# A change to a kernel

A Trainium2 kernel in Tile for eight cores. Each change is traced through the code before it is run; then its result is given, and at the end why.

## The inputs

From the reference program:

~~~python
kernel_name = 'mk_adj_resnorm_d4_adj_512_45ee3c'
~~~

The reference program's inputs, by name, type and shape, before any split over the cores:

~~~text
x: bfloat16 [2708, 512]
adj: bfloat16 [2708, 2708]
L0_gnn_W: bfloat16 [512, 512]
L0_gnn_b: bfloat16 [512]
L1_gnn_W: bfloat16 [512, 512]
L1_gnn_b: bfloat16 [512]
L2_gnn_W_stack: bfloat16 [2, 512, 1024]
L3_gnn_W: bfloat16 [8, 512, 64]
L3_gnn_b: bfloat16 [8, 64]
~~~

## The kernel

This version passes the check below.

~~~python
from concourse import bass, mybir
from concourse.replica_groups import get_cc_xor_peer_info
BF = mybir.dt.bfloat16
F32 = mybir.dt.float32
OP = mybir.AluOpType
ACT = mybir.ActivationFunctionType
AX = mybir.AxisListType
ET = mybir.EngineType
NN = 2708
D = 512
R8 = 8
Q = 113
QP = 114
QM = 112
NS = 7
NT = 3
NO = Q * NT
NP = NO * R8
GROUPS = [list(range(8))]
STARTS = [max(339 * r - 4, 0) for r in range(R8)]
ROWS = "R p f -> S p R f"
def input_shard_spec():
    return {}
def kernel(tc, ins, outs):
    nc = tc.nc
    x_d, a_d = ins["x"], ins["adj"]
    out = outs[0]
    pid = nc.sync.partition_id()
    start = nc.s_assert_within(pid * 339 - 4 + ((8 - pid) >> 3) * 4, 0, 2369)
    with (
        tc.sbuf_pool(name="sb", bufs=1) as sb,
        tc.psum_pool(name="ps", bufs=8) as ps,
        tc.manual_schedule(engines={ET.PE, ET.Pool, ET.DVE, ET.Activation, ET.SP}),
    ):
        uid = [0]
        def nm_(p):
            uid[0] += 1
            return "%s_%d" % (p, uid[0])
        def bank(shape, dt=F32):
            return ps.tile(shape, dt, tag="b", name=nm_("bk"))
        def S(shape, dt=BF, tag=None, name="t"):
            n = nm_(name)
            return sb.tile(shape, dt, tag=tag or n, name=n)
        def blk(b, n):
            return b[:, 0:n * QP].rearrange("p (a b) -> p a b", a=n)[:, :, 0:Q]
        w1n = S([128, 4, D], tag="bigC2")
        nc.scalar.dma_start(out=w1n[:], in_=ins["L1_gnn_W"][:, :].rearrange("(c p) o -> p c o", p=128))
        anat = [S([Q, NP], tag=tg) for tg in ("p0", "p1", "bigC0")]
        for rt in range(NT):
            nc.gpsimd.memset(anat[rt][:, 335:339], 0.0)
        xtail = S([128, D])
        nc.gpsimd.memset(xtail[:], 0.0)
        xs = [S([128, NS, D], tag="bigA%d" % t) for t in range(NT)]
        xhi = x_d[335:NN, :].rearrange("(r t q) f -> t r q f", r=7, t=NT)
        xlo = x_d[0:NO, :].rearrange("(t q) f -> t q f", t=NT)
        def load_a(rt):
            nc.sync.dma_start(out=anat[rt][:, 339:NP], in_=a_d[bass.ds(start + Q * rt, Q), 335:NN])
            nc.sync.dma_start(out=anat[rt][:, 0:335], in_=a_d[bass.ds(start + Q * rt, Q), 0:335])
        def load_x(t):
            nc.sync.dma_start(
                out=xs[t][16:128, :, :].rearrange("p s f -> p (s f)"),
                in_=xhi[t, :, 0:QM, :].rearrange("r (a s) f -> r a (s f)", a=16))
            nc.sync.dma_start(
                out=xs[t][0:16, :, :].rearrange("a s f -> a (s f)"),
                in_=xlo[t, 0:QM, :].rearrange("(a s) f -> a (s f)", a=16))
        load_a(0)
        load_a(1)
        load_x(0)
        load_a(2)
        load_x(1)
        load_x(2)
        for t in range(NT):
            nc.sync.dma_start(out=xtail[t * 8 + 1:t * 8 + 8, :], in_=xhi[t, :, QM, :])
            nc.sync.dma_start(out=xtail[t * 8:t * 8 + 1, :], in_=xlo[t, QM:Q, :])
        xown = S([Q, NT, D])
        nc.sync.dma_start(
            out=xown[:], in_=x_d[bass.ds(start, NO), :].rearrange("(t q) f -> q t f", q=Q))
        w0 = S([128, 4, D])
        nc.sync.dma_start(out=w0[:], in_=ins["L0_gnn_W"][:, :].rearrange("(c p) o -> p c o", p=128))
        b0, b1, b3 = S([Q, D]), S([Q, D]), S([Q, D])
        nc.sync.dma_start(out=b0[:], in_=ins["L0_gnn_b"][:].partition_broadcast(Q))
        wh = [S([128, 4, D]) for l in range(2)]
        wsl = S([64, 2, D])
        for l in range(2):
            src = ins["L2_gnn_W_stack"][l, :, :]
            nc.sync.dma_start(out=wh[l][:], in_=src[:, 0:D].rearrange("(c p) o -> p c o", p=128))
            nc.sync.dma_start(out=wsl[:, l, :], in_=src[bass.ds(pid * 64, 64), D:2 * D])
        w3 = S([128, 4, 8, 64])
        for h in range(8):
            nc.sync.dma_start(
                out=w3[:, :, h, :], in_=ins["L3_gnn_W"][h, :, :].rearrange("(c p) e -> p c e", p=128))
        nc.sync.dma_start(out=b1[:], in_=ins["L1_gnn_b"][:].partition_broadcast(Q))
        nc.sync.dma_start(
            out=b3[:], in_=ins["L3_gnn_b"][:, :].rearrange("h e -> (h e)").partition_broadcast(Q))
        nc.scalar.preload_act_table_set("natural_log_exp_and_others")
        ident = S([128, 128])
        nc.gpsimd.memset(ident[:], 1.0)
        nc.gpsimd.affine_select(
            out=ident[:], in_=ident[:], compare_op=OP.is_equal, fill=0.0, base=0,
            pattern=[[-1, 128]], channel_multiplier=1,
        )
        eps = S([128, 2], F32)
        nc.gpsimd.memset(eps[:, 0:1], 1e-5)
        nc.gpsimd.memset(eps[:, 1:2], 1e-8)
        atail = S([128, NT, Q])
        nc.gpsimd.memset(atail[:], 0.0)
        ptl = S([128, NT, Q])
        nc.gpsimd.memset(ptl[:], 0.0)
        tails = [S([128, D]) for _ in range(4)]
        for tl in tails:
            nc.gpsimd.memset(tl[:], 0.0)
        def wT(dst, src):
            for c in range(4):
                b = bank([128, 1024], BF)
                for o in range(4):
                    nc.tensor.transpose(b[:, o * 128:(o + 1) * 128], src[:, o, c * 128:(c + 1) * 128], ident[:])
                if c % 2:
                    nc.vector.tensor_copy(dst[:, c, :], b[:, 0:512])
                else:
                    nc.scalar.copy(dst[:, c, :], b[:, 0:512])
        w1T = S([128, 4, D])
        wT(w1T, w1n)
        at = [S([128, NS, NT, Q]) for t in range(NT)]
        deg, degm, dinv, rsum, dis, dg = (S([Q, NT], F32) for _ in range(6))
        rpart = S([Q, NT, 4], F32)
        diag = S([Q, NT, Q])
        junks = S([Q, 4, NP], tag="gt")
        aps, apts = {}, {}
        def permute(rt):
            av = anat[rt][:].rearrange("p (r t q) -> p t r q", r=R8, t=NT)
            aps[rt] = S([Q, NT, NS, R8, 16], tag="pT%d" % rt)
            apts[rt] = S([Q, NT, R8], tag="apt%d" % rt)
            for t in range(NT):
                src = av[:, t, :, 0:QM].rearrange("p r (a s) -> p r a s", a=16)
                dst = aps[rt][:, t, :, :, :].rearrange("p s r a -> p r a s")
                if t == 1:
                    nc.vector.tensor_scalar(
                        out=dst, in0=src, scalar1=1.0, scalar2=None, op0=OP.mult, op1=OP.add,
                        accum_out=rpart[:, rt, t:t + 1])
                else:
                    nc.scalar.activation(
                        out=dst, in_=src, func=ACT.Copy, accum_out=rpart[:, rt, t:t + 1])
            nc.vector.tensor_scalar(
                out=apts[rt][:], in0=av[:, :, :, QM], scalar1=1.0, scalar2=None, op0=OP.mult, op1=OP.add,
                accum_out=rpart[:, rt, 3:4])
        def transpose_a(rt):
            for t in range(NT):
                b = bank([128, 1024], BF)
                for s in range(NS):
                    nc.tensor.transpose(
                        b[:, s * QP:s * QP + Q], aps[rt][:, t, s, :, :].rearrange("p r a -> p (r a)"), ident[:Q, :Q])
                if t == 2:
                    nc.tensor.transpose(
                        b[:24, NS * QP:NS * QP + Q], apts[rt][:].rearrange("p t r -> p (t r)"), ident[:Q, :Q])
                    nc.vector.tensor_copy(atail[:24, rt, :], b[:24, NS * QP:NS * QP + Q])
                nc.vector.tensor_copy(at[t][:, :, rt, :], blk(b, NS))
        def degrees(rt):
            c = slice(rt, rt + 1)
            nc.vector.tensor_scalar(
                out=junks[:, rt, :], in0=anat[rt][:], scalar1=0.0, scalar2=None,
                op0=OP.not_equal, op1=OP.add, accum_out=deg[:, c])
            nc.vector.tensor_scalar(out=degm[:, c], in0=deg[:, c], scalar1=1.0, scalar2=None, op0=OP.max)
            nc.vector.tensor_scalar(out=dg[:, c], in0=degm[:, c], scalar1=1.0, scalar2=None, op0=OP.add)
            nc.vector.tensor_scalar(
                out=diag[:, rt, :], in0=ident[:Q, :Q], scalar1=dg[:, c], scalar2=None, op0=OP.mult)
            nc.vector.reciprocal(dinv[:, c], degm[:, c])
            nc.vector.tensor_reduce(out=rsum[:, c], in_=rpart[:, rt, :], axis=AX.X, op=OP.add)
        def agg(acc, rt, xk, xtl, ak, atl, t, s0=0, s1=NS, first=False, last=False):
            if t == NT:
                s0, s1 = 0, 1
            for s in range(s0, s1):
                for f in range(4):
                    fs = slice(f * 128, (f + 1) * 128)
                    lhsT = xk[t][:, s, fs] if t < NT else xtl[:, fs]
                    rhs = ak[t][:, s, rt, :] if t < NT else atl[:, rt, :]
                    nc.tensor.matmul(
                        acc[:, f * Q:(f + 1) * Q], lhsT=lhsT, rhs=rhs,
                        start=(first and s == 0 and f == 0), stop=(last and f == 3),
                        skip_group_check=True)
        def evac(acc, rt):
            g = S([128, 4, Q], tag="aggT%d" % rt)
            nc.scalar.copy(g[:].rearrange("p a b -> p (a b)"), acc[:, 0:4 * Q])
            return g
        def proj(g, w):
            p = bank([Q, 512])
            for f in range(4):
                nc.tensor.matmul(p[:], lhsT=g[:, f, :], rhs=w[:, f, :], start=(f == 0), stop=(f == 3))
            return p
        st = S([Q, NT, 6], F32)
        mv = S([Q, NT, 2], F32)
        rs = S([Q, NT], F32)
        def ln_stats(y, rt):
            nc.vector.bn_stats(out=st[:, rt, :], in_=y)
            nc.vector.bn_aggr(out=mv[:, rt, :], in_=st[:, rt, :])
        def rstd(rt):
            nc.scalar.activation(out=rs[:, rt:rt + 1], in_=mv[:, rt, 1:2], func=ACT.Ln, bias=eps[:Q, 0:1])
            nc.scalar.activation(out=rs[:, rt:rt + 1], in_=rs[:, rt:rt + 1], func=ACT.Exp, scale=-0.5)
        def norm(o, y, rt, sc=None, eng=None):
            (eng or nc.vector).tensor_scalar(
                out=o, in0=y, scalar1=mv[:, rt, 0:1],
                scalar2=(rs[:, rt:rt + 1] if sc is None else sc),
                op0=OP.subtract, op1=OP.mult)
        def ytile(rt):
            return S([Q, D], F32, tag="y%d" % rt)
        def res(which):
            return [S([Q, D], F32, tag="%s%d" % (which, rt)) for rt in range(NT)]
        def big(which):
            return [S([128, NS, D], tag="big%s%d" % (which, t)) for t in range(NT)]
        def bigT():
            return S([128, NT, R8, 4, Q], tag="gt")
        def xrow(rt):
            return S([Q, D], tag="xr%d" % rt)
        def make_xT(xr, rt):
            b = bank([128, 1024], BF)
            for f in range(4):
                nc.tensor.transpose(b[:, f * QP:f * QP + Q], xr[:, f * 128:(f + 1) * 128], ident[:Q, :Q])
            o = S([128, 4, Q], tag="xTo%d" % rt)
            nc.scalar.copy(o[:], blk(b, 4))
            return o
        def send_rows(cc, g, tl, xr, rt, sem):
            n = cc.remote_dma_broadcast_einops(
                g[rt][:], xr[0:QM, :], remote_sem=sem, repeat="R (a s) f -> S (R a) s f", sizes=dict(a=16))
            n += cc.remote_dma_broadcast_einops(
                tl[rt * 8:(rt + 1) * 8, :], xr[QM:Q, :], remote_sem=sem, repeat="R p f -> S (R p) f")
            return n
        def share_row(cc, g, tl, xr, rt, sem):
            n = send_rows(cc, g, tl, xr, rt, sem)
            cc.wait_inc(sem, n, acquire=[g[rt][:], tl[rt * 8:(rt + 1) * 8, :]])
        def send_T(cc, gT, xT, rt, sem):
            return cc.remote_dma_broadcast_einops(
                gT[:, rt, :, :, :].rearrange("p r f q -> p r (f q)"), xT[:].rearrange("p f q -> p (f q)"),
                remote_sem=sem, repeat=ROWS)
        a0 = (xs, xtail, at, atail)
        accs = {}
        def fin0(rt):
            agg(accs[rt], rt, *a0, NT)
            for f in range(4):
                nc.tensor.matmul(
                    accs[rt][:, f * Q:(f + 1) * Q], lhsT=xown[:, rt, f * 128:(f + 1) * 128],
                    rhs=diag[:, rt, :], start=False, stop=(f == 3), skip_group_check=True)
            return evac(accs[rt], rt)
        g1 = big("B")
        x1 = res("ra")
        sc1 = S([Q, NT], F32)
        mfull = S([128, 2, 4, R8, 64])
        cm = tc.collective(replica_groups=GROUPS, shared_outs=[g[:] for g in g1] + [tails[0][:], mfull[:]], sems=4)
        cc = cm.__enter__()
        inc = []
        ys = []
        ys = {}
        def post0(rt, p):
            y = ys[rt] = ytile(rt)
            nc.vector.scalar_tensor_tensor(
                out=y[:], in0=p[:], scalar=dinv[:, rt:rt + 1], in1=b0[:], op0=OP.mult, op1=OP.add)
            nc.vector.scalar_tensor_tensor(
                out=y[:], in0=y[:], scalar=0.0, in1=xown[:, rt, :], op0=OP.max, op1=OP.add)
            ln_stats(y[:], rt)
        def post0b(rt):
            rstd(rt)
            nc.vector.tensor_tensor(out=sc1[:, rt:rt + 1], in0=rs[:, rt:rt + 1], in1=dis[:, rt:rt + 1], op=OP.mult)
            xr = xrow(rt)
            norm(xr[:], ys[rt][:], rt, sc1[:, rt:rt + 1])
            share_row(cc, g1, tails[0], xr, rt, cc.sems[rt])
        permute(0)
        permute(1)
        transpose_a(0)
        transpose_a(1)
        permute(2)
        degrees(0)
        for rt in range(2):
            accs[rt] = bank([128, 512])
            agg(accs[rt], rt, *a0, 0, first=True)
        transpose_a(2)
        degrees(1)
        degrees(2)
        nc.scalar.activation(out=dis[:], in_=rsum[:], func=ACT.Ln, bias=eps[:Q, 1:2])
        nc.scalar.activation(out=dis[:], in_=dis[:], func=ACT.Exp, scale=-0.5)
        agg(accs[0], 0, *a0, 1)
        agg(accs[1], 1, *a0, 1)
        agg(accs[0], 0, *a0, 2)
        e0 = fin0(0)
        agg(accs[1], 1, *a0, 2, 0, 4)
        post0(0, proj(e0, w0))
        agg(accs[1], 1, *a0, 2, 4, NS)
        e1 = fin0(1)
        post0b(0)
        accs[2] = bank([128, 512])
        agg(accs[2], 2, *a0, 0, 0, 4, first=True)
        post0(1, proj(e1, w0))
        agg(accs[2], 2, *a0, 0, 4, NS)
        post0b(1)
        stg = [S([128, 4, D], tag="bigC%d" % l) for l in range(2)]
        msl = S([128, 2, 4, 64])
        wsT = [S([128, 4, 64]) for l in range(2)]
        def prep(l):
            wT(stg[l], wh[l])
            b = bank([128, 1024], BF)
            for e in range(4):
                nc.tensor.transpose(b[:, e * 64:(e + 1) * 64], wsl[:, l, e * 128:(e + 1) * 128], ident[:64, :64])
            nc.scalar.copy(wsT[l][:].rearrange("p a b -> p (a b)"), b[:, 0:256])
        agg(accs[2], 2, *a0, 1)
        prep(0)
        agg(accs[2], 2, *a0, 2, 0, 4)
        prep(1)
        agg(accs[2], 2, *a0, 2, 4, NS)
        e2 = fin0(2)
        for l in range(2):
            b = bank([128, 512])
            for f in range(4):
                for e in range(4):
                    nc.tensor.matmul(
                        b[:, f * 64:(f + 1) * 64], lhsT=stg[l][:, e, f * 128:(f + 1) * 128], rhs=wsT[l][:, e, :],
                        start=(f == 0 and e == 0), stop=(f == 3 and e == 3), skip_group_check=True)
            nc.scalar.copy(msl[:, l, :, :].rearrange("p a b -> p (a b)"), b[:, 0:256])
        incm = cc.remote_dma_broadcast_einops(
            mfull[:].rearrange("p l f r o -> p (l f) r o"), msl[:].rearrange("p l f o -> p (l f) o"),
            remote_sem=cc.sems[3], repeat="R p b o -> S p b R o")
        cc.wait_inc(cc.sems[3], incm, acquire=[mfull[:]])
        post0(2, proj(e2, w0))
        post0b(2)
        cm.__exit__(None, None, None)
        for rt in range(NT):
            norm(x1[rt][:], ys[rt][:], rt, eng=nc.gpsimd)
            nc.gpsimd.tensor_tensor(out=x1[rt][:], in0=x1[rt][:], in1=b1[:], op=OP.add)
        def conv(args, w, post, postb, mid=lambda i: None):
            acc = [bank([128, 512]) for _ in range(NT)]
            for rt in range(NT):
                agg(acc[rt], rt, *args, 0, first=True)
            agg(acc[0], 0, *args, 1)
            agg(acc[1], 1, *args, 1)
            agg(acc[0], 0, *args, 2)
            agg(acc[0], 0, *args, NT, last=True)
            e = evac(acc[0], 0)
            agg(acc[1], 1, *args, 2, 0, 4)
            post(0, proj(e, w))
            agg(acc[1], 1, *args, 2, 4, NS)
            agg(acc[1], 1, *args, NT, last=True)
            e = evac(acc[1], 1)
            postb(0)
            agg(acc[2], 2, *args, 1, 0, 4)
            post(1, proj(e, w))
            agg(acc[2], 2, *args, 1, 4, NS)
            mid(0)
            postb(1)
            agg(acc[2], 2, *args, 2)
            agg(acc[2], 2, *args, NT, last=True)
            e = evac(acc[2], 2)
            mid(1)
            post(2, proj(e, w))
            mid(2)
            postb(2)
        def qproj(l, xT, rt):
            q = S([128, 4, Q], tag="qT%d" % rt)
            b = bank([128, 512])
            for o in range(4):
                for f in range(4):
                    nc.tensor.matmul(
                        b[:, o * Q:(o + 1) * Q],
                        lhsT=mfull[:, l, f, 2 * o:2 * o + 2, :].rearrange("p r o -> p (r o)"), rhs=xT[:, f, :],
                        start=(f == 0 and o == 0), stop=(f == 3 and o == 3), skip_group_check=True)
            nc.scalar.copy(q[:].rearrange("p a b -> p (a b)"), b[:, 0:4 * Q])
            return q
        g2, g2T = big("C"), bigT()
        x2 = res("rb")
        xTo, qT, xrs, ys, inc, incT = {}, {}, {}, {}, [], []
        cm = tc.collective(
            replica_groups=GROUPS, shared_outs=[g[:] for g in g2] + [g2T[:]] + [tails[1][:]], sems=2 * NT)
        cc = cm.__enter__()
        def post1(rt, p):
            y = ys[rt] = ytile(rt)
            nc.vector.scalar_tensor_tensor(
                out=y[:], in0=p[:], scalar=dis[:, rt:rt + 1], in1=x1[rt][:], op0=OP.mult, op1=OP.add)
            ln_stats(y[:], rt)
        def post1b(rt):
            rstd(rt)
            xrs[rt] = xrow(rt)
            norm(xrs[rt][:], ys[rt][:], rt)
        def share_T(rt):
            xTo[rt] = make_xT(xrs[rt], rt)
            n = send_T(cc, gT_next, xTo[rt], rt, cc.sems[rt])
            cc.wait_inc(cc.sems[rt], n, acquire=[gT_next[:, rt, :, :, :]])
        gT_next = g2T
        def mid1(i):
            if i < 2:
                share_T(i)
            if i > 0:
                qT[i - 1] = qproj(0, xTo[i - 1], i - 1)
            if i == 1:
                share_row(cc, g2, tails[1], xrs[0], 0, cc.sems[NT])
        conv((g1, tails[0], at, atail), w1T, post1, post1b, mid1)
        def late1():
            share_T(2)
            qT[2] = qproj(0, xTo[2], 2)
            for rt in range(1, NT):
                share_row(cc, g2, tails[1], xrs[rt], rt, cc.sems[NT + rt])
            cm.__exit__(None, None, None)
            for rt in range(NT):
                norm(x2[rt][:], ys[rt][:], rt, eng=nc.gpsimd)
        def gat(g, tl, gT, qT, w, p2tag, post, postb, late, late_at, mid=lambda i: None):
            pT = [S([128, NS, NT, Q], tag="pT%d" % t) for t in range(NT)]
            rinv = S([Q, NT], F32)
            nb = [S([Q, 10], F32, tag="nb%d" % rt) for rt in range(NT)]
            s6 = [S([Q, NT, 2], F32, tag="s6_%d" % rt) for rt in range(NT)]
            sw = [S([Q, NT, 2], F32, tag="sw_%d" % rt) for rt in range(NT)]
            cf = [S([Q, NT], F32, tag="cf%d" % rt) for rt in range(NT)]
            ps_ = [S([Q, NP], tag=tg) for tg in ("p0", "p1", p2tag)]
            def scores(rt, t):
                bs = []
                for h in range(2):
                    b = bank([Q, 512])
                    n = 4 - h
                    last = t == NT - 1 and h == 1
                    for f in range(4):
                        rhs = gT[:, t, :, f, 0:QM].rearrange("p r (a s) -> p s r a", a=16)[:, 4 * h:4 * h + n]
                        nc.tensor.matmul(
                            b[:, 0:128 * n].rearrange("p (s r a) -> p s r a", s=n, a=16), lhsT=qT[rt][:, f, :],
                            rhs=rhs, start=(f == 0), stop=(f == 3 and not last), skip_group_check=True)
                    if last:
                        for f in range(4):
                            nc.tensor.matmul(
                                b[:, 384:408].rearrange("p (t r) -> p t r", t=NT), lhsT=qT[rt][:, f, :],
                                rhs=gT[:, :, :, f, QM], start=False, stop=(f == 3), skip_group_check=True)
                        nc.vector.memset(b[:, 15:272:128], -1e30)
                        nc.vector.memset(b[:, 400:401], -1e30)
                    w_ = (408 if last else 384) if h else 512
                    k = 3 * t + 1 + h
                    nc.vector.tensor_reduce(
                        out=nb[rt][:, k:k + 1], in_=b[:, 0:w_], axis=AX.X, op=OP.max, negate=True)
                    bs.append((b, w_))
                lo = 3 * t if t else 1
                nm = nb[rt][:, 3 * t + 3:3 * t + 4]
                nc.vector.tensor_reduce(out=nm, in_=nb[rt][:, lo:3 * t + 3], axis=AX.X, op=OP.min)
                if t == NT - 1:
                    nc.scalar.activation(
                        out=cf[rt][:], in_=nb[rt][:, 3:10:3], func=ACT.Exp, scale=-1.0, bias=nm)
                    for u in range(NT - 1):
                        pv = ps_[rt][:, 896 * u:896 * u + 896]
                        nc.vector.tensor_scalar(
                            out=pv, in0=pv, scalar1=cf[rt][:, u:u + 1], scalar2=None, op0=OP.mult)
                for h in range(2):
                    b, w_ = bs[h]
                    c0 = 896 * t + 512 * h
                    nc.scalar.activation(
                        out=ps_[rt][:, c0:c0 + w_], in_=b[:, 0:w_], func=ACT.Exp,
                        bias=nm, accum_out=s6[rt][:, t, h:h + 1])
            def sums(rt):
                nc.vector.tensor_tensor(
                    out=sw[rt][:], in0=s6[rt][:], in1=cf[rt][:].unsqueeze(2).to_broadcast([Q, NT, 2]), op=OP.mult)
                nc.vector.tensor_reduce(out=rinv[:, rt:rt + 1], in_=sw[rt][:], axis=AX.XY, op=OP.add)
                nc.vector.reciprocal(rinv[:, rt:rt + 1], rinv[:, rt:rt + 1])
            def ptrans(rt):
                p = ps_[rt]
                for t in range(NT):
                    b = bank([128, 1024], BF)
                    for s in range(NS):
                        nc.tensor.transpose(
                            b[:, s * QP:s * QP + Q], p[:, 896 * t + 128 * s:896 * t + 128 * s + 128], ident[:Q, :Q])
                    if t == NT - 1:
                        nc.tensor.transpose(b[:24, NS * QP:NS * QP + Q], p[:, 2688:2712], ident[:Q, :Q])
                    nc.vector.tensor_tensor(
                        out=pT[t][:, :, rt, :], in0=blk(b, NS), in1=at[t][:, :, rt, :], op=OP.mult)
                    if t == NT - 1:
                        nc.vector.tensor_tensor(
                            out=ptl[:24, rt, :], in0=b[:24, NS * QP:NS * QP + Q], in1=atail[:24, rt, :], op=OP.mult)
            args = (g, tl, pT, ptl)
            for k, (rt, t) in enumerate(((0, 0), (1, 0), (2, 0), (0, 1), (1, 1), (0, 2), (1, 2), (2, 1))):
                scores(rt, t)
                if k == late_at:
                    late()
            ptrans(0)
            scores(2, 2)
            ptrans(1)
            acc = bank([128, 512])
            for t in range(NT):
                agg(acc, 0, *args, t, first=(t == 0))
            agg(acc, 0, *args, NT, last=True)
            e = evac(acc, 0)
            ptrans(2)
            for rt in range(NT):
                sums(rt)
            post(0, proj(e, w), rinv)
            acc = bank([128, 512])
            agg(acc, 1, *args, 0, first=True)
            postb(0)
            agg(acc, 1, *args, 1)
            mid(0)
            agg(acc, 1, *args, 2)
            agg(acc, 1, *args, NT, last=True)
            e = evac(acc, 1)
            acc = bank([128, 512])
            agg(acc, 2, *args, 0, first=True)
            post(1, proj(e, w), rinv)
            agg(acc, 2, *args, 1)
            postb(1)
            mid(1)
            agg(acc, 2, *args, 2)
            agg(acc, 2, *args, NT, last=True)
            e = evac(acc, 2)
            mid(2)
            post(2, proj(e, w), rinv)
            postb(2)
        g3 = big("A")
        qT2 = {}
        cm2 = [None]
        def post2(rt, p, rinv):
            y = ytile(rt)
            nc.vector.scalar_tensor_tensor(
                out=y[:], in0=p[:], scalar=rinv[:, rt:rt + 1], in1=x2[rt][:], op0=OP.mult, op1=OP.add)
            xrs[rt] = S([Q, D], tag="xz%d" % rt)
            nc.vector.scalar_tensor_tensor(
                out=xrs[rt][:], in0=y[:], scalar=0.01, in1=y[:], op0=OP.mult, op1=OP.max)
        def mid2(i):
            nonlocal cc, gT_next
            if i == 0:
                gT_next = bigT()
                cm2[0] = tc.collective(
                    replica_groups=GROUPS, shared_outs=[g[:] for g in g3] + [gT_next[:]] + [tails[2][:]], sems=2 * NT)
                cc = cm2[0].__enter__()
            if i < 2:
                share_T(i)
                share_row(cc, g3, tails[2], xrs[i], i, cc.sems[NT + i])
            if i > 0:
                qT2[i - 1] = qproj(1, xTo[i - 1], i - 1)
        gat(g2, tails[1], g2T, qT, wh[0], "bigB0", post2, lambda rt: None, late1, 1, mid2)
        qT2[1] = qproj(1, xTo[1], 1)
        def late2():
            share_T(2)
            share_row(cc, g3, tails[2], xrs[2], 2, cc.sems[NT + 2])
            qT2[2] = qproj(1, xTo[2], 2)
            cm2[0].__exit__(None, None, None)
        x3 = res("ra")
        ys3 = {}
        state = {}
        z1 = dict(xrs)
        def post3(rt, p, rinv):
            y = ys3[rt] = ytile(rt)
            nc.vector.scalar_tensor_tensor(
                out=y[:], in0=p[:], scalar=rinv[:, rt:rt + 1], in1=z1[rt][:], op0=OP.mult, op1=OP.add)
            nc.vector.scalar_tensor_tensor(
                out=y[:], in0=y[:], scalar=0.01, in1=y[:], op0=OP.mult, op1=OP.max)
            nc.vector.tensor_tensor(out=y[:], in0=y[:], in1=x2[rt][:], op=OP.add)
            ln_stats(y[:], rt)
        def post3b(rt):
            if rt == 0:
                state["g4"] = big("B")
                state["cm"] = tc.collective(
                    replica_groups=GROUPS, shared_outs=[g[:] for g in state["g4"]] + [tails[3][:]], sems=NT)
                state["cc"] = state["cm"].__enter__()
            c, g4 = state["cc"], state["g4"]
            rstd(rt)
            xr = xrow(rt)
            norm(xr[:], ys3[rt][:], rt)
            share_row(c, g4, tails[3], xr, rt, c.sems[rt])
        gat(g3, tails[2], gT_next, qT2, wh[1], "bigC0", post3, post3b, late2, 0)
        state["cm"].__exit__(None, None, None)
        for rt in range(NT):
            norm(x3[rt][:], ys3[rt][:], rt, eng=nc.gpsimd)
            nc.gpsimd.tensor_tensor(out=x3[rt][:], in0=x3[rt][:], in1=b3[:], op=OP.add)
        g5 = [S([Q, R8, D], tag="bigC%d" % t) for t in range(NT)]
        cm5 = tc.collective(replica_groups=GROUPS, shared_outs=[g[:] for g in g5], sems=NT)
        cc = cm5.__enter__()
        def post4(rt, p):
            y = ys[rt] = ytile(rt)
            nc.vector.tensor_tensor(out=y[:], in0=p[:], in1=x3[rt][:], op=OP.add)
            ln_stats(y[:], rt)
        def post4b(rt):
            rstd(rt)
            xrs[rt] = xrow(rt)
            norm(xrs[rt][:], ys[rt][:], rt)
        conv((state["g4"], tails[3], at, atail), w3[:].rearrange("p c h e -> p c (h e)"), post4, post4b)
        for arm in tc.SwitchCoreId([ET.Pool, ET.SP]):
            lg = arm.logical
            if lg % 8:
                to = get_cc_xor_peer_info(lg, lg % 8, node_id_4=arm.node_id_4)
                for t in range(NT):
                    cc.remote_dma(
                        g5[t][:, lg % 8, :], xrs[t][:], remote_sem=cc.sems[t], pid=to.peer_pid,
                        routing_id=to.peer_routing_id, dma_engine_mask=to.peer_dma_mask)
            else:
                n = sum(
                    bin(get_cc_xor_peer_info(lg + r, r, node_id_4=arm.node_id_4).peer_dma_mask).count("1")
                    for r in range(1, R8))
                cc.wait_entry_barrier(synchronizes=[g[:] for g in g5])
                for t in range(NT):
                    cc.wait_inc(cc.sems[t], n, acquire=[g5[t][:]])
                for t in range(NT):
                    k = Q - 4 if t == NT - 1 else Q
                    nc.sync.dma_start(out=out[Q * t:Q * t + k, :], in_=xrs[t][:k, :])
                    nc.sync.dma_start(
                        out=out[335:NN, :].rearrange("(r t q) f -> t q r f", r=7, t=NT)[t, :, :, :],
                        in_=g5[t][:, 1:R8, :])
        cm5.__exit__(None, None, None)
~~~

## The check

Each version is built for the chip and then run in the instruction-level simulator with its race detector on. The run must end, and the outputs must be finite and agree with the reference within bounds. A version can fail by a data race, a semaphore race, a deadlock, NaN or inf, wrong values, a read of memory that it has not written, or a refusal by the build. The simulator fills memory that was never written with NaN and refuses most reads of bytes that still belong to an earlier tile. Tile gives a tile its slot at its first write; tiles of one tag take their slots in the order in which the code first writes them, while other ready work may be reordered; a deadlock over slots is found when the kernel is built. The race detector takes semaphore waits and drains, with what follows from them, as order. Queue order serves between TensorE's matmuls and transposes, except in the row-tile case below; on another engine it does not order a compute instruction's write after an earlier compute instruction's read, whatever the distance. It also counts as data races, when nothing orders them, two engines on one PSUM bank and 32-partition quadrant, reads included; two matmuls from different row tiles of one tiling mode into one bank and quadrant; and two Pool instructions in which different Q7 cores both read or both write the same 16 partitions, the cores being counted from each operand's start partition. A wait on an engine's compute instruction covers its earlier compute instructions. Most reads of SBUF or PSUM bytes last written under another tensor's name are refused, padding included.

## Change 1, to the kernel above

~~~diff
--- before.py
+++ after.py
@@ -43,6 +43,8 @@
             return sb.tile(shape, dt, tag=tag or n, name=n)
         def blk(b, n):
             return b[:, 0:n * QP].rearrange("p (a b) -> p a b", a=n)[:, :, 0:Q]
+        tails = [S([128, D]) for _ in range(4)]
+        nc.vector.memset(tails[0][:], 0.0)
         w1n = S([128, 4, D], tag="bigC2")
         nc.scalar.dma_start(out=w1n[:], in_=ins["L1_gnn_W"][:, :].rearrange("(c p) o -> p c o", p=128))
         anat = [S([Q, NP], tag=tg) for tg in ("p0", "p1", "bigC0")]
@@ -64,8 +66,8 @@
                 out=xs[t][0:16, :, :].rearrange("a s f -> a (s f)"),
                 in_=xlo[t, 0:QM, :].rearrange("(a s) f -> a (s f)", a=16))
         load_a(0)
+        load_x(0)
         load_a(1)
-        load_x(0)
         load_a(2)
         load_x(1)
         load_x(2)
@@ -106,9 +108,13 @@
         nc.gpsimd.memset(atail[:], 0.0)
         ptl = S([128, NT, Q])
         nc.gpsimd.memset(ptl[:], 0.0)
-        tails = [S([128, D]) for _ in range(4)]
-        for tl in tails:
+        for tl in tails[1:]:
             nc.gpsimd.memset(tl[:], 0.0)
+        warm = bank([128, 512])
+        for i in range(24):
+            nc.tensor.matmul(
+                warm[:], lhsT=tails[0][:, 0:128], rhs=tails[0][:], start=(i == 0), stop=(i == 23),
+                skip_group_check=True)
         def wT(dst, src):
             for c in range(4):
                 b = bank([128, 1024], BF)
@@ -179,12 +185,19 @@
                         skip_group_check=True)
         def evac(acc, rt):
             g = S([128, 4, Q], tag="aggT%d" % rt)
-            nc.scalar.copy(g[:].rearrange("p a b -> p (a b)"), acc[:, 0:4 * Q])
+            if rt < NT - 1:
+                nc.scalar.copy(g[:].rearrange("p a b -> p (a b)"), acc[:, 0:4 * Q])
+            else:
+                nc.vector.tensor_copy(g[:, 0:2, :].rearrange("p a b -> p (a b)"), acc[:, 0:2 * Q])
+                nc.scalar.copy(g[:, 2:4, :].rearrange("p a b -> p (a b)"), acc[:, 2 * Q:4 * Q])
             return g
-        def proj(g, w):
-            p = bank([Q, 512])
+        def proj(g, w, p=None):
+            fresh = p is None
+            p = bank([Q, 512]) if fresh else p
             for f in range(4):
-                nc.tensor.matmul(p[:], lhsT=g[:, f, :], rhs=w[:, f, :], start=(f == 0), stop=(f == 3))
+                nc.tensor.matmul(
+                    p[:], lhsT=g[:, f, :], rhs=w[:, f, :], start=(fresh and f == 0), stop=(f == 3),
+                    skip_group_check=True)
             return p
         st = S([Q, NT, 6], F32)
         mv = S([Q, NT, 2], F32)
@@ -262,14 +275,15 @@
             norm(xr[:], ys[rt][:], rt, sc1[:, rt:rt + 1])
             share_row(cc, g1, tails[0], xr, rt, cc.sems[rt])
         permute(0)
+        transpose_a(0)
         permute(1)
-        transpose_a(0)
+        accs[0] = bank([128, 512])
+        agg(accs[0], 0, *a0, 0, first=True)
         transpose_a(1)
         permute(2)
         degrees(0)
-        for rt in range(2):
-            accs[rt] = bank([128, 512])
-            agg(accs[rt], rt, *a0, 0, first=True)
+        accs[1] = bank([128, 512])
+        agg(accs[1], 1, *a0, 0, first=True)
         transpose_a(2)
         degrees(1)
         degrees(2)
@@ -278,16 +292,17 @@
         agg(accs[0], 0, *a0, 1)
         agg(accs[1], 1, *a0, 1)
         agg(accs[0], 0, *a0, 2)
+        accs[2] = bank([128, 512])
+        agg(accs[2], 2, *a0, 0, first=True)
         e0 = fin0(0)
         agg(accs[1], 1, *a0, 2, 0, 4)
         post0(0, proj(e0, w0))
         agg(accs[1], 1, *a0, 2, 4, NS)
         e1 = fin0(1)
         post0b(0)
-        accs[2] = bank([128, 512])
-        agg(accs[2], 2, *a0, 0, 0, 4, first=True)
+        agg(accs[2], 2, *a0, 1, 0, 4)
         post0(1, proj(e1, w0))
-        agg(accs[2], 2, *a0, 0, 4, NS)
+        agg(accs[2], 2, *a0, 1, 4, NS)
         post0b(1)
         stg = [S([128, 4, D], tag="bigC%d" % l) for l in range(2)]
         msl = S([128, 2, 4, 64])
@@ -298,7 +313,6 @@
             for e in range(4):
                 nc.tensor.transpose(b[:, e * 64:(e + 1) * 64], wsl[:, l, e * 128:(e + 1) * 128], ident[:64, :64])
             nc.scalar.copy(wsT[l][:].rearrange("p a b -> p (a b)"), b[:, 0:256])
-        agg(accs[2], 2, *a0, 1)
         prep(0)
         agg(accs[2], 2, *a0, 2, 0, 4)
         prep(1)
@@ -322,7 +336,7 @@
         for rt in range(NT):
             norm(x1[rt][:], ys[rt][:], rt, eng=nc.gpsimd)
             nc.gpsimd.tensor_tensor(out=x1[rt][:], in0=x1[rt][:], in1=b1[:], op=OP.add)
-        def conv(args, w, post, postb, mid=lambda i: None):
+        def conv(args, w, post, postb, mid=lambda i: None, init=lambda rt: None):
             acc = [bank([128, 512]) for _ in range(NT)]
             for rt in range(NT):
                 agg(acc[rt], rt, *args, 0, first=True)
@@ -332,13 +346,13 @@
             agg(acc[0], 0, *args, NT, last=True)
             e = evac(acc[0], 0)
             agg(acc[1], 1, *args, 2, 0, 4)
-            post(0, proj(e, w))
+            post(0, proj(e, w, init(0)))
             agg(acc[1], 1, *args, 2, 4, NS)
             agg(acc[1], 1, *args, NT, last=True)
             e = evac(acc[1], 1)
             postb(0)
             agg(acc[2], 2, *args, 1, 0, 4)
-            post(1, proj(e, w))
+            post(1, proj(e, w, init(1)))
             agg(acc[2], 2, *args, 1, 4, NS)
             mid(0)
             postb(1)
@@ -346,7 +360,7 @@
             agg(acc[2], 2, *args, NT, last=True)
             e = evac(acc[2], 2)
             mid(1)
-            post(2, proj(e, w))
+            post(2, proj(e, w, init(2)))
             mid(2)
             postb(2)
         def qproj(l, xT, rt):
@@ -388,15 +402,17 @@
             if i == 1:
                 share_row(cc, g2, tails[1], xrs[0], 0, cc.sems[NT])
         conv((g1, tails[0], at, atail), w1T, post1, post1b, mid1)
-        def late1():
-            share_T(2)
+        def late1(k):
+            if k == 1:
+                share_T(2)
+                return
             qT[2] = qproj(0, xTo[2], 2)
             for rt in range(1, NT):
                 share_row(cc, g2, tails[1], xrs[rt], rt, cc.sems[NT + rt])
             cm.__exit__(None, None, None)
             for rt in range(NT):
                 norm(x2[rt][:], ys[rt][:], rt, eng=nc.gpsimd)
-        def gat(g, tl, gT, qT, w, p2tag, post, postb, late, late_at, mid=lambda i: None):
+        def gat(g, tl, gT, qT, w, p2tag, post, postb, late, mid=lambda i: None):
             pT = [S([128, NS, NT, Q], tag="pT%d" % t) for t in range(NT)]
             rinv = S([Q, NT], F32)
             nb = [S([Q, 10], F32, tag="nb%d" % rt) for rt in range(NT)]
@@ -463,10 +479,10 @@
                         nc.vector.tensor_tensor(
                             out=ptl[:24, rt, :], in0=b[:24, NS * QP:NS * QP + Q], in1=atail[:24, rt, :], op=OP.mult)
             args = (g, tl, pT, ptl)
-            for k, (rt, t) in enumerate(((0, 0), (1, 0), (2, 0), (0, 1), (1, 1), (0, 2), (1, 2), (2, 1))):
+            for k, (rt, t) in enumerate(((0, 0), (1, 0), (0, 1), (2, 0), (1, 1), (0, 2), (1, 2), (2, 1))):
                 scores(rt, t)
-                if k == late_at:
-                    late()
+                if k == 1 or k == 2:
+                    late(k)
             ptrans(0)
             scores(2, 2)
             ptrans(1)
@@ -521,14 +537,16 @@
                 share_row(cc, g3, tails[2], xrs[i], i, cc.sems[NT + i])
             if i > 0:
                 qT2[i - 1] = qproj(1, xTo[i - 1], i - 1)
-        gat(g2, tails[1], g2T, qT, wh[0], "bigB0", post2, lambda rt: None, late1, 1, mid2)
+        gat(g2, tails[1], g2T, qT, wh[0], "bigB0", post2, lambda rt: None, late1, mid2)
         qT2[1] = qproj(1, xTo[1], 1)
-        def late2():
-            share_T(2)
+        def late2(k):
+            if k == 1:
+                share_T(2)
+                return
             share_row(cc, g3, tails[2], xrs[2], 2, cc.sems[NT + 2])
             qT2[2] = qproj(1, xTo[2], 2)
             cm2[0].__exit__(None, None, None)
-        x3 = res("ra")
+        x3 = [S([Q, D], tag="xb%d" % rt) for rt in range(NT)]
         ys3 = {}
         state = {}
         z1 = dict(xrs)
@@ -551,23 +569,27 @@
             xr = xrow(rt)
             norm(xr[:], ys3[rt][:], rt)
             share_row(c, g4, tails[3], xr, rt, c.sems[rt])
-        gat(g3, tails[2], gT_next, qT2, wh[1], "bigC0", post3, post3b, late2, 0)
+        gat(g3, tails[2], gT_next, qT2, wh[1], "bigC0", post3, post3b, late2)
         state["cm"].__exit__(None, None, None)
         for rt in range(NT):
-            norm(x3[rt][:], ys3[rt][:], rt, eng=nc.gpsimd)
-            nc.gpsimd.tensor_tensor(out=x3[rt][:], in0=x3[rt][:], in1=b3[:], op=OP.add)
+            norm(ys3[rt][:], ys3[rt][:], rt, eng=nc.gpsimd)
+            nc.gpsimd.tensor_tensor(out=x3[rt][:], in0=ys3[rt][:], in1=b3[:], op=OP.add)
         g5 = [S([Q, R8, D], tag="bigC%d" % t) for t in range(NT)]
         cm5 = tc.collective(replica_groups=GROUPS, shared_outs=[g[:] for g in g5], sems=NT)
         cc = cm5.__enter__()
         def post4(rt, p):
-            y = ys[rt] = ytile(rt)
-            nc.vector.tensor_tensor(out=y[:], in0=p[:], in1=x3[rt][:], op=OP.add)
-            ln_stats(y[:], rt)
+            ys[rt] = p
+            ln_stats(p[:], rt)
+        def init4(rt):
+            p = bank([Q, 512])
+            nc.tensor.matmul(
+                p[:], lhsT=ident[:Q, :Q], rhs=x3[rt][:], start=True, stop=False, skip_group_check=True)
+            return p
         def post4b(rt):
             rstd(rt)
             xrs[rt] = xrow(rt)
             norm(xrs[rt][:], ys[rt][:], rt)
-        conv((state["g4"], tails[3], at, atail), w3[:].rearrange("p c h e -> p c (h e)"), post4, post4b)
+        conv((state["g4"], tails[3], at, atail), w3[:].rearrange("p c h e -> p c (h e)"), post4, post4b, init=init4)
         for arm in tc.SwitchCoreId([ET.Pool, ET.SP]):
             lg = arm.logical
             if lg % 8:
~~~

### Trace

**Step 1. The hunks in order.**
1. `tails` moves to the top; `tails[0]` is zeroed on VectorE.
2. `load_x(0)` goes before `load_a(1)`.
3. Pool zeroes `tails[1:]`; a new PSUM tile `warm` (tag "b") takes 24 matmuls on `tails[0]`.
4. `evac` splits the `rt == 2` copy between VectorE and ScalarE; `proj` may continue in a given bank.
5. `transpose_a(0)` and the `accs[0]` aggregation move ahead.
6. `accs[2]` starts earlier and its t=1 part is split.
7. `conv` gains `init`.
8. `late` is called with k=1 and k=2, and the score order becomes (0,0), (1,0), (0,1), (2,0).
9. `x3` becomes three bf16 tiles under new tags `xb0` to `xb2`; the Pool norm is in place in `ys3`.
10. `post4` leaves its sum in PSUM; `init4` adds `x3` through an identity matmul.

**Step 2. `tails` and `warm`.** Who writes the bytes that `warm` reads? `nc.vector.memset(tails[0][:], 0.0)` writes all 128×512 under the same tensor, before any matmul. The operands are bf16, K=128, M=128, N=512, which is one bank of fp32. Matmul i=0 has `start=True` and i=23 has `stop=True`. Nothing reads `warm`, so its slot frees after matmul 23. Remote rows land in `tails[0]` later, under the collective that lists it. Closed.

**Step 3. Load order and the first aggregation.** `agg(accs[0], 0, *a0, 0, first=True)` reads `at[0][:, s, 0, :]`, written by `transpose_a(0)`, and `xs[0]`, written by the two DMAs of `load_x(0)` (partitions 16–127 and 0–15, all 128 together). `transpose_a(0)` reads `aps[0]`, from `permute(0)`, now directly above. Could `transpose_a(1)` touch the same columns? It writes `at[t][:, :, 1, :]`, a different index. Closed.

**Step 4. PSUM slots in the first layer.** There are 8 slots. At the first write of `accs[2]`, `accs[0]` and `accs[1]` are live, and the transpose banks are drained by VectorE copies queued before. Next come p0 and p1: five live at most, and `prep` takes banks one at a time, each emptied by a ScalarE or VectorE copy. `accs[2]` runs t=0 whole, t=1 as 0–4 and 4–7, then t=2 as 0–4 and 4–7, then the tail and own rows. Every s of every t appears once, and `start` is true only at t=0, s=0, f=0. No cycle appears.

**Step 5. The split `evac`.** Both engines read one bank and all quadrants. The Trainium skill's PSUM page says that such a pair collides even for two reads. Tile serializes any same-bank pair of two engines within a tensor, and `acc` is one tensor. Columns 0–225 and 226–451 cover 4·113 = 452. No column is lost, and the order is kept.

**Step 6. `late` and the score order.** First `gat`: k=0 reads `qT[0]` and k=1 reads `qT[1]`, both made in `mid1`. After k=1, `share_T(2)` runs. k=2 is (0,1), which needs only `qT[0]`. After k=2, `qT[2]` is made. k=3 is (2,0), its first user. In the second `gat`, `qT2[1]` is made before the call and `qT2[2]` after k=2. For each rt, t still ascends: rt=0 at k=0,2,5; rt=1 at 1,4,6; rt=2 at 3,7 and after. `cm` closes inside `late(2)`, before `agg` reads `g`. Each `scores` call holds two banks, released by its own Exp reads. Holds.

**Step 7. `init4` and `post4`.** `ident[:Q,:Q]` and `x3` are bf16, and the contraction is 113 on both. `start=True` overwrites all of `p`; `proj` then has `fresh` false, so all four matmuls add. The result is x3 + g·w, as before but for rounding of x3 to bf16. `bn_stats` reads PSUM on VectorE with 512 columns, and `norm` has one PSUM tensor input and a bf16 SBUF output: legal. Bank p stays live until `postb`; three accs and at most two such banks fit in 8. The Pool ops touch only SBUF. In `conv` number one `init` returns None, so `fresh` is true.

**Step 8. Space.** Does the new tag fit? `x1 = res("ra")` still needs its 3×2048 bytes, so `xb0..2` add 3×1024 = 3072. Per partition, padded to 32 bytes:
- bigC0–2 (sized by `g5`, 8·512·2 = 8192): 24576. p0, p1 (5440 each): 10880. Sum 35456.
- xtail 1024, bigA 3×7168 = 21504, xown 3072, w0 4096, biases 3072: sum 68224.
- wh 8192, wsl 2048, w3 4096, ident 256, eps 32: sum 82848.
- atail and ptl 1408, tails 4096, w1T 4096, at 3×4768 = 14304: sum 106752.
- six degree tiles 192, rpart 64, diag 704, gt 21696: sum 129408.
- pT 3×5376 = 16128, apt 192, aggT 3×928 = 2784, st/mv/rs 160: sum 148672.
- y, ra, rb 3×6144 = 18432, bigB 21504, xr 3072, xTo 2784, sc1 32: sum 194496.
- mfull 8192, msl 1024, wsT 1024, qT 2784, xz 3072: sum 210592.
- two rinv 64, nb 192, s6, sw, cf 288: sum 211136.

The SBUF page of the Trainium skill gives 224 KiB less a 16 KiB descriptor scratch: 229376 − 16384 = 212992. The version before fits with 1856 to spare. After the change the total is 214208, which is 1216 over.

**Step 9. Does padding decide it?** Dropping every pad takes off about 892 bytes: 213316, still 324 over. Could a tag have shrunk? `ra` keeps fp32 for `x1`, `y` keeps fp32 for `post0` to `post3`, and the bigC size is still set by `g5`. No tag disappears, and every tag sits in one pool with `bufs=1`. Lifetimes do not merge different tags. The excess stands, if the limit is the stated one; the page writes it as approximate.

**Step 10. Weighing.** Order, banks and shapes close in steps 2 to 7. The one place left open is the three tiles `xb%d`, 3072 bytes where 1856 remain. A space refusal comes at the build, before any run, on every schedule. The forecast is that the build refuses the kernel for lack of SBUF; the margin is small, so some doubt remains over the exact limit.

Verdict before the run: the build refuses it (chance of passing: 36 in 100).

### Result

The version was refused by the build.

~~~text
ValueError: Not enough space for pool "sb" with 209.1875 kb per partition, max_allocated=0 in MemoryType.SB. There was 207.8740234375 kb per partition left
Pool allocated at kernel.py:39
~~~

## Trying a fix

Steps 8 and 9 found this fault: pool "sb" asks 209.1875 kb, which is exactly the 214208 bytes of step 8, against 207.8740234375 kb left, about 212863 bytes. The three tags `xb0` to `xb2` add 3072. A repair must return at least 1345 bytes; the dead `ra` slots can hold `x3`.

~~~diff
--- before.py
+++ after.py
@@ -547,5 +547,5 @@
             qT2[2] = qproj(1, xTo[2], 2)
             cm2[0].__exit__(None, None, None)
-        x3 = [S([Q, D], tag="xb%d" % rt) for rt in range(NT)]
+        x3 = [S([Q, D], tag="ra%d" % rt) for rt in range(NT)]
         ys3 = {}
         state = {}
~~~

The total falls by 3072 to 211136 bytes, 206.1875 kb, some 1727 bytes under the limit. `x1` has its last read in `post1`, long before Pool first writes `x3`, so the slots are free, and `x3` stays bf16 for `init4`. The new risk is what the refusal hid: the PSUM slots, the split `evac`, the `late` order and the rounding of `x3`. Steps 2 to 7 found these sound, so a pass is likely. Chance of passing: 87 in 100.

The patched version passed the check.

The run confirms the space fault and its repair; it does not test the other hunks one by one, and the patched version was not run on a chip. The patch cures the fault for the check. It gives up only the separate slots for `x3`, whose first writes now wait for the last use of `x1`. The `xz%d` tags, 1024 bytes each and dead after `post3`, would likely serve as well.

## Why change 1 failed

Without `offset=`, tiles share a slot only under one tag, and a tag is sized to its largest tile; with `bufs=1` each new tag in a pool then adds its full bytes per partition. The rule shows in the code's `tag=` use and in how Tile's pools work. Before the change `x3 = res("ra")` reused the slots of `x1`, which kept the pool within the limit.

On a chip. The build refuses this version, so no program exists and nothing reaches a chip.

The trace in hindsight. The forecast was right, and for the real cause. Step 8 decided it with a sum that the message bears out to the byte.

False in step 8: "212992" as the limit, where the message gives 212863; so "1856 to spare" should be 1727 and "1216 over" should be 1345. False in step 9: "still 324 over"; its 892 bytes of padding recount correctly, but 213316 exceeds 212863 by 453. Step 10 repeats "1856 remain", again 1727.

The wrong limit took the page's approximate 208 KiB as exact; the result settles that doubt. Steps 2 to 7 named no second fault, and the patched version, which keeps those hunks, passed.

To carry over. When a change moves a late tile from a shared tag to a new one in a nearly full pool with `bufs=1`, add the padded bytes of all tags: a smaller dtype saves nothing while the old tag keeps its earlier, larger tile.
